# A change to a kernel

A Trainium2 kernel in Tile for eight cores. Each change is traced through the code before it is run; then its result is given, and at the end why.

## The inputs

From the reference program:

~~~python
kernel_name = 'mk_xattn_seq_d1_seqx_r2_51e4e8'
~~~

The reference program's inputs, by name, type and shape, before any split over the cores:

~~~text
x: bfloat16 [4, 2048, 640]
ctx_768: bfloat16 [4, 154, 384]
L0_xattn_Wq: bfloat16 [640, 640]
L0_xattn_Wk: bfloat16 [384, 640]
L0_xattn_Wv: bfloat16 [384, 640]
L0_xattn_Wq_ca: bfloat16 [4, 640]
L0_xattn_Wk_ca: bfloat16 [384, 640]
L0_xattn_Wv_ca: bfloat16 [384, 640]
L0_xattn_Wout: bfloat16 [640, 640]
L0_xattn_b_out: bfloat16 [640]
~~~

## The kernel

This version passes the check below.

~~~python
import ml_dtypes
import numpy as np
from concourse import mybir, bass
from concourse.libnrt import PhysicalAddress, get_dma_mask_from_physical, logical_to_physical_core_id
BATCH = ("core_a", "core_b")
F32 = mybir.dt.float32
BF = mybir.dt.bfloat16
ALU = mybir.AluOpType
AX = mybir.AxisListType
ACTF = mybir.ActivationFunctionType
H, NH, D, SK, CAD, S = 640, 8, 80, 150, 384, 2048
SC = float(1.0 / np.sqrt(80.0))
CQ = 193
PAIRS = [(j, h) for j in range(5) for h in range(NH) if max(128 * j, D * h) < min(128 * j + 128, D * h + D)]
JH = [[h for (jj, h) in PAIRS if jj == j] for j in range(5)]
JOFF = [PAIRS.index((j, JH[j][0])) for j in range(5)]
def input_shard_spec():
    return {"x": (BATCH, None, None), "ctx_768": (BATCH, None, None)}
def _consts():
    p = np.arange(128)
    m = np.zeros((128, 5, 8), np.float32)
    for j in range(5):
        for h in range(8):
            v = 128 * j + p - D * h
            m[:, j, h] = (v >= 0) & (v < D)
    mask2 = np.stack([((p // 4) % 8) == h for h in range(8)], 1).astype(np.float32)
    sel = np.zeros((128, 128), np.float32)
    for t in range(4):
        sel[t] = (p % 4) == t
    cb = np.concatenate([np.eye(128, dtype=np.float32), sel, m.reshape(128, 40), mask2], 1).astype(ml_dtypes.bfloat16)
    idx = np.linspace(0, CAD - 1, S).astype(np.int64)
    e = np.zeros((2, 98, 1024), np.float32)
    for half in range(2):
        for t in range(1024):
            w = t // 512
            c = idx[1024 * half + t] - 191 * half - 95 * w
            e[half, c, t] = 1.0
    return cb, e.astype(ml_dtypes.bfloat16)
def kernel(tc, ins, outs):
    nc = tc.nc
    out = outs[0]
    x, ctx = ins["x"], ins["ctx_768"]
    W = {k: ins["L0_xattn_" + k][:] if k == "b_out" else ins["L0_xattn_" + k][:, :] for k in ("Wq", "Wk", "Wv", "Wq_ca", "Wk_ca", "Wv_ca", "Wout", "b_out")}
    cb, e = _consts()
    id_d = nc.inline_tensor(np.eye(128, dtype=np.float32), name="const_i")
    cb_d = nc.inline_tensor(cb, name="const_b")
    e_d = nc.inline_tensor(e, name="const_e")
    pid = nc.sync.partition_id()
    half = nc.sync.snap(pid % 2)
    big = tc.sbuf_pool(name="big", bufs=1)
    work = tc.sbuf_pool(name="work", bufs=2)
    psA = tc.psum_pool(name="psA", bufs=2)
    psB = tc.psum_pool(name="psB", bufs=3)
    psU = tc.psum_pool(name="psU", bufs=1)
    with big as bp, work as wp, psA as pa, psB as pb, psU as pu:
        T = lambda shape, dt, name: bp.tile(shape, dt, name=name)
        NT = 8
        y = [T([128, H], BF, f"y{i}") for i in range(NT)]
        EN = mybir.EngineType
        early = tc.sbuf_pool(name="early", bufs=1)
        ep = early.__enter__()
        T2 = lambda shape, dt, name: ep.tile(shape, dt, name=name)
        ctx1 = T2([128, CAD], BF, "ctx1")
        ctx2 = T2([26, CAD], BF, "ctx2")
        can = T2([4, CAD], BF, "can")
        wqca = T2([4, H], BF, "wqca")
        cbt = T([128, cb.shape[1]], BF, "cbt")
        et = T([98, 1024], BF, "et")
        xT = T2([128, 5, S], BF, "xT")
        wq = T2([128, 5, H], BF, "wq")
        wqT = T2([128, 5, H], BF, "wqT")
        wk = T2([128, 3, H], BF, "wk")
        wv = T2([128, 3, H], BF, "wv")
        wkca = T2([128, 3, H], BF, "wkca")
        wvca = T2([128, 3, H], BF, "wvca")
        wo = T([128, 5, H], BF, "wo")
        xb = T([128, NT, H], BF, "xb")
        bb = T([128, H], BF, "bb")
        wz = T2([128, 512], BF, "wz")
        def wload(eng, t, w):
            eng.dma_start(out=t[:], in_=w.rearrange("(k p) f -> p k f", p=128))
        tok0 = [half * 1024, half * 1024 + 512, 1024 - half * 1024, 1536 - half * 1024]
        def xtload(g):
            nc.sync.dma_start_transpose(out=xT[:, :, 512 * g:512 * g + 512], in_=x[0, bass.ds(tok0[g], 512), :])
        manual = tc.manual_schedule(engines={EN.PE, EN.Activation, EN.DVE, EN.Pool, EN.SP})
        manual.__enter__()
        idf_t = T([128, 128], F32, "idf")
        idf = idf_t[:]
        nc.scalar.dma_start(out=cbt[:], in_=cb_d[:, :])
        nc.scalar.dma_start(out=wqca[:], in_=W["Wq_ca"])
        nc.scalar.dma_start(out=can[:], in_=ctx[0, 150:154, :])
        xtload(0)
        nc.scalar.dma_start(out=ctx1[:], in_=ctx[0, 0:128, :])
        nc.scalar.dma_start(out=ctx2[:], in_=ctx[0, 128:154, :])
        wload(nc.scalar, wq, W["Wq"])
        halfv = nc.vector.snap(nc.vector.partition_id() % 2)
        xtload(1)
        nc.sync.dma_start_transpose(out=wqT[:], in_=W["Wq"])
        xtload(2)
        xtload(3)
        nc.sync.dma_start(out=et[:], in_=e_d[bass.ds(half, 1), :, :].squeeze(0))
        nc.sync.dma_start(out=xb[:], in_=x[0, bass.ds(half * 1024, 1024), :].rearrange("(t p) f -> p t f", p=128))
        nc.sync.dma_start(out=idf, in_=id_d[:, :])
        nc.sync.dma_start(out=bb[:], in_=W["b_out"].partition_broadcast(128))
        wload(nc.sync, wo, W["Wout"])
        mask1 = cbt[:, 256:296].rearrange("p (j h) -> p j h", h=8)
        mask2 = cbt[:, 296:304]
        idb = cbt[:, 0:128]
        sel = cbt[0:4, 128:256]
        bank = lambda dt=F32, nm="pb": pb.tile([128, 512 if dt == F32 else 1024], dt, name="pb")
        nc.vector.memset(wz[:], 0.0)
        dummy = wp.tile([128, 1], F32, name="dummy")
        nc.scalar.activation(dummy[:], wz[:, 0:1], ACTF.Exp)
        encT = T2([128, 3, 288], BF, "encT")
        caT = T2([128, 3, 160], BF, "caT")
        xbt = T2([128, 16, 8, 32], BF, "xbt")
        vz = T([128, 10, 160], BF, "vz")
        pp = [T([128, 8, 160], BF, f"pp{i}") for i in range(2)]
        nc.gpsimd.memset(encT[:, :, 144:160], 0.0)
        nc.gpsimd.memset(caT[:], 0.0)
        nc.gpsimd.memset(xbt[:], 0.0)
        nc.gpsimd.memset(xbt[:, :, :, 24:25], 1.0)
        nc.gpsimd.memset(vz[:], 0.0)
        for t in pp:
            nc.gpsimd.memset(t[:, :, 150:160], 0.0)
        ps = bank()
        for i in range(8):
            nc.tensor.matmul(ps[:], wz[:, 0:128], wz[:], start=True, stop=True)
        ps = bank(BF)
        for j in range(5):
            nc.tensor.transpose(ps[:, 4 * j:4 * j + 4], wqca[:, 128 * j:128 * j + 128], idb[0:4, 0:4])
        wbd = T2([128, 5, 8, 4], BF, "wbd")
        nc.vector.tensor_tensor(
            wbd[:], ps[:, 0:20].rearrange("p (j t) -> p j t", t=4).unsqueeze(2).to_broadcast([128, 5, 8, 4]),
            mask1.unsqueeze(3).to_broadcast([128, 5, 8, 4]), ALU.mult)
        ps = bank()
        nc.tensor.matmul(ps[:, 0:CAD], sel, can[:], start=True, stop=True)
        psca = ps
        cabd = T2([128, 8, CQ], BF, "cabd")
        def cabuild(h0, h1):
            nc.vector.tensor_tensor(
                cabd[:, h0:h1], psca[:, bass.ds(halfv * 191, CQ)].unsqueeze(1).to_broadcast([128, h1 - h0, CQ]),
                mask2[:, h0:h1].unsqueeze(2).to_broadcast([128, h1 - h0, CQ]), ALU.mult)
        cabd2 = cabd[:].rearrange("p h c -> p (h c)")
        mu = T([128, 1], F32, "mu")
        kp = T([128, 4, 128], BF, "kp")
        qT = T([128, 5, 1024], BF, "qT")
        pca = {}
        def enctr():
            ps = bank(BF)
            ps3 = ps[:, 0:480].rearrange("p (k c) -> p k c", c=160)
            for k in range(3):
                nc.tensor.transpose(ps3[:, k, 0:128], ctx1[:, 128 * k:128 * k + 128], idb)
                nc.tensor.transpose(ps3[:, k, 128:154], ctx2[:, 128 * k:128 * k + 128], idb[0:26, 0:26])
            nc.vector.tensor_copy(encT[:, :, 0:150], ps3[:, :, 0:150])
            nc.vector.tensor_copy(caT[:, :, 150:154], ps3[:, :, 150:154])
            nc.vector.tensor_copy(encT[:, :, 160:288], encT[:, :, 0:128])
        def kprime(g):
            ps = bank()
            for k in range(5):
                for q in range(4):
                    nc.tensor.matmul(ps[32 * q:32 * q + 32, 0:128], wbd[:, k].rearrange("p h t -> p (h t)"),
                                     xT[:, k, 512 * g + 128 * q:512 * g + 128 * q + 128],
                                     start=(k == 0), stop=(k == 4), skip_group_check=True)
            if g == 0:
                for k in range(5):
                    for q in range(4):
                        nc.tensor.matmul(ps[32 * q:32 * q + 32, 128:129], wbd[:, k].rearrange("p h t -> p (h t)"),
                                         xT[:, k, 0:1], start=False, stop=(k == 4), skip_group_check=True)
                nc.vector.tensor_scalar(kp[:, g, :], ps[:, 0:128], ps[:, 128:129], SC, op0=ALU.subtract, op1=ALU.mult)
                nc.vector.tensor_copy(mu[:], ps[:, 128:129])
                return
            nc.vector.tensor_scalar(kp[:, g, :], ps[:, 0:128], mu[:], SC, op0=ALU.subtract, op1=ALU.mult)
        def quad(g, hp):
            if hp == 0:
                pca[g] = ep.tile([128, 4, 8 * CQ], BF, name="pca", bufs=3)
            t = pca[g]
            ss = [pa.tile([128, 2, 512], F32, name="s") for _ in range(2)]
            for q in range(4):
                nc.tensor.matmul(ss[q // 2][:, q % 2, 0:2 * CQ], kp[32 * q:32 * q + 32, g, :],
                                 cabd2[32 * q:32 * q + 32, 2 * CQ * hp:2 * CQ * hp + 2 * CQ], start=True, stop=True)
            for a in range(2):
                nc.scalar.activation(t[:, 2 * a:2 * a + 2, 2 * CQ * hp:2 * CQ * hp + 2 * CQ], ss[a][:, :, 0:2 * CQ], ACTF.Exp)
        def qproj(g, m, eng=None):
            ps = bank()
            for k in range(5):
                nc.tensor.matmul(ps[:], wq[:, k, 128 * m:128 * m + 128], xT[:, k, 512 * g:512 * g + 512],
                                 start=(k == 0), stop=(k == 4))
            if eng is None:
                nc.vector.tensor_copy(qT[:, m, 512 * g:512 * g + 512], ps[:])
            else:
                nc.scalar.copy(qT[:, m, 512 * g:512 * g + 512], ps[:])
        u = pu.tile([128, 512], F32, name="u")
        def xbproj(g):
            for a in range(2):
                ps = bank()
                p4 = ps[:].rearrange("p (t h x) -> p t h x", t=2, h=8)
                for t in range(2):
                    kt = 4 * g + 2 * a + t
                    for j in range(5):
                        n = len(JH[j])
                        nc.tensor.matmul(p4[:, t, JH[j][0]:JH[j][0] + n, 0:24], xT[:, j, 128 * kt:128 * kt + 128],
                                         bbk[:, JOFF[j]:JOFF[j] + n, :],
                                         start=(t == 0 and j == 0), stop=(j == 4), skip_group_check=True)
                nc.vector.tensor_copy(xbt[:, 4 * g + 2 * a:4 * g + 2 * a + 2, :, 0:24], p4[:, :, :, 0:24])
        def capv(g):
            for q in range(4):
                kt = 4 * g + q
                for h in range(8):
                    r = 32 * (h % 4)
                    nc.tensor.matmul(u[r:r + 32, CQ * (h // 4):CQ * (h // 4) + CQ], xbt[:, kt, h, :],
                                     pca[g][:, q, CQ * h:CQ * h + CQ],
                                     start=(kt == 0 and h < 4), stop=(kt == 15), skip_group_check=True)
        kb = T([128, 12, SK], BF, "kb")
        def kproj(j0, j1):
            ps = bank()
            for j in range(j0, j1):
                for k in range(3):
                    nc.tensor.matmul(ps[:, SK * (j - j0):SK * (j - j0) + SK], wk[:, k, 128 * j:128 * j + 128], encT[:, k, 0:SK],
                                     start=(j == j0 and k == 0), stop=(k == 2), skip_group_check=True)
            for j in range(j0, j1):
                n = len(JH[j])
                nc.vector.scalar_tensor_tensor(
                    kb[:, JOFF[j]:JOFF[j] + n, :], ps[:, SK * (j - j0):SK * (j - j0) + SK].unsqueeze(1).to_broadcast([128, n, SK]), SC,
                    mask1[:, j, JH[j][0]:JH[j][0] + n].unsqueeze(2).to_broadcast([128, n, SK]), op0=ALU.mult, op1=ALU.mult)
        k2 = T([128, 5, 4], F32, "k2")
        k2d = T([128, 5, 3], F32, "k2d")
        k2b = T([128, 5, 8, 3], BF, "k2b")
        bbk = T([128, 12, 24], BF, "bbk")
        def k2proj():
            ps = bank()
            pk = ps[:, 0:20].rearrange("p (j t) -> p j t", t=4)
            for j in range(5):
                for k in range(3):
                    nc.tensor.matmul(pk[:, j, :], wkca[:, k, 128 * j:128 * j + 128], caT[:, k, 150:154],
                                     start=(j == 0 and k == 0), stop=(k == 2), skip_group_check=True)
            nc.vector.tensor_scalar_mul(k2[:], pk, SC)
            nc.vector.tensor_tensor(k2d[:], k2[:, :, 0:3], k2[:, :, 3:4].to_broadcast([128, 5, 3]), ALU.subtract)
            nc.vector.tensor_tensor(k2b[:], k2d[:].unsqueeze(2).to_broadcast([128, 5, 8, 3]),
                                    mask1.unsqueeze(3).to_broadcast([128, 5, 8, 3]), ALU.mult)
        def bproj():
            ps = bank()
            pbm = ps[:, 0:120].rearrange("p (j x) -> p j x", x=24)
            for jo in range(5):
                for j in range(5):
                    nc.tensor.matmul(pbm[:, jo, :], wqT[:, j, 128 * jo:128 * jo + 128], k2b[:, j].rearrange("p h t -> p (h t)"),
                                     start=(jo == 0 and j == 0), stop=(j == 4), skip_group_check=True)
            for j in range(5):
                n = len(JH[j])
                nc.vector.tensor_tensor(
                    bbk[:, JOFF[j]:JOFF[j] + n, :], pbm[:, j, :].unsqueeze(1).to_broadcast([128, n, 24]),
                    mask1[:, j, JH[j][0]:JH[j][0] + n].unsqueeze(2).to_broadcast([128, n, 24]), ALU.mult)
        VC = [sorted({(128 * c) // 160, (128 * c + 127) // 160}) for c in range(10)]
        def vproj(cs, eng):
            ps = bank()
            off, cps = 0, []
            for c in cs:
                n = 80 * len(VC[c])
                st = (128 * c) % 160
                h0 = VC[c][0]
                for k in range(3):
                    nc.tensor.matmul(ps[:, off:off + n], encT[:, k, st:st + 128], wv[:, k, 80 * h0:80 * h0 + n],
                                     start=(c == cs[0] and k == 0), stop=(k == 2), skip_group_check=True)
                split = 160 - st if st else 128
                for i, h in enumerate(VC[c]):
                    lo, hi = (0, min(split, 128)) if i == 0 else (split, 128)
                    r = lo
                    while r < hi:
                        step = min(hi - r, {0: 128, 32: 32, 64: 64, 96: 32}[r])
                        cps.append((r, step, c, 80 * i, off + 80 * i))
                        r += step
                off += n
            for r, step, c, o, po in cps:
                if eng == "act":
                    nc.scalar.copy(vz[r:r + step, c, o:o + 80], ps[r:r + step, po:po + 80])
                else:
                    nc.vector.tensor_copy(vz[r:r + step, c, o:o + 80], ps[r:r + step, po:po + 80])
        v2 = T([128, 2, 4, 80], BF, "v2")
        def v2proj():
            for a in range(2):
                ps = bank()
                for k in range(3):
                    nc.tensor.matmul(ps[:, 0:320], caT[:, k, 26:154], wvca[:, k, 320 * a:320 * a + 320], start=(k == 0), stop=(k == 2))
                nc.vector.tensor_copy(v2[96:128, a].rearrange("p h d -> p (h d)"), ps[96:128, 0:320])
        def v2place():
            for h in range(4):
                c, r = divmod(160 * h + 150, 128)
                nc.sync.dma_start(out=vz[r:r + 4, c::5, 0:80], in_=v2[124:128, :, h, :])
        def warm(n):
            ps = bank()
            for i in range(n):
                nc.tensor.matmul(ps[:], wz[:, 0:128], wz[:], start=True, stop=True)
        p2e = T([128, NT, 8, 4], F32, "p2e")
        s4 = T([98, 2, 8, 4], F32, "s4")
        nc.vector.memset(s4[:], 0.0)
        def expand():
            ps = bank()
            for i in range(NT):
                nc.tensor.matmul(ps[:, 32 * i:32 * i + 32], et[:, 128 * i:128 * i + 128], p2[:, i // 4, :],
                                 start=(i == 0), stop=True, skip_group_check=True)
            nc.vector.tensor_copy(p2e[:].rearrange("p i h t -> p (i h t)"), ps[:, 0:256])
        st = {}
        def score(i, a):
            tk = slice(128 * i, 128 * i + 128)
            if a == 0:
                st[i] = dict(nm=wp.tile([128, 8], F32, name="nm"), l=wp.tile([128, 8], F32, name="l"), rl=wp.tile([128, 8], F32, name="rl"),
                             PT=wp.tile([128, 10, 128], BF, name="PT"), O=wp.tile([128, 8, 80], BF, name="O"), OT=wp.tile([128, 5, 128], BF, name="OT"))
            nm, l = st[i]["nm"], st[i]["l"]
            s = pa.tile([128, 2, 512], F32, name="s")
            for b in range(2):
                hp = 2 * a + b
                ops = []
                for j in range(5):
                    hs = [h for h in JH[j] if h // 2 == hp]
                    if hs:
                        ops.append((j, hs))
                ops.sort(key=lambda z: -len(z[1]))
                for n_, (j, hs) in enumerate(ops):
                    o = SK * (hs[0] - 2 * hp)
                    nc.tensor.matmul(s[:, b, o:o + SK * len(hs)], qT[:, j, tk],
                                     kb[:, PAIRS.index((j, hs[0])):PAIRS.index((j, hs[0])) + len(hs), :],
                                     start=(n_ == 0), stop=(n_ == len(ops) - 1), skip_group_check=True)
            nc.vector.tensor_reduce(nm[:, 4 * a:4 * a + 4], s[:, :, 0:300].rearrange("p b (h k) -> p b h k", k=SK), AX.X, ALU.max, negate=True)
            st[i][a] = s
        def expo(i, a):
            P, nm, l, s = pp[i % 2], st[i]["nm"], st[i]["l"], st[i][a]
            for k in range(4):
                h = 4 * a + k
                nc.scalar.activation(P[:, h, 0:SK], s[:, k // 2, SK * (k % 2):SK * (k % 2) + SK], ACTF.Exp,
                                     bias=nm[:, h:h + 1], accum_out=l[:, h:h + 1])
        def pca_(i, a):
            P, l = pp[i % 2], st[i]["l"]
            hs = slice(4 * a, 4 * a + 4)
            nc.gpsimd.tensor_tensor(P[:, hs, 150:154], p2e[:, i, hs, :], l[:, hs].unsqueeze(2).to_broadcast([128, 4, 4]), ALU.mult)
        def ptr(i, a):
            PT = st[i]["PT"]
            Pf = pp[i % 2][:].rearrange("p h k -> p (h k)")
            ps = bank(BF)
            for c in range(5):
                cc_ = 5 * a + c
                nc.tensor.transpose(ps[:, 128 * c:128 * c + 128], Pf[:, 128 * cc_:128 * cc_ + 128], idb)
            if a:
                nc.vector.tensor_copy(PT[:, 5:10, :].rearrange("p c t -> p (c t)"), ps[:, 0:640])
            else:
                nc.scalar.copy(PT[:, 0:5, :].rearrange("p c t -> p (c t)"), ps[:, 0:640])
        def pv(i, a):
            PT, O, rl, l = st[i]["PT"], st[i]["O"], st[i]["rl"], st[i]["l"]
            ps = bank()
            for c in range(5 * a, 5 * a + 5):
                n = 80 * len(VC[c])
                o = 80 * (VC[c][0] - 4 * a)
                nc.tensor.matmul(ps[:, o:o + n], PT[:, c, :], vz[:, c, 0:n], start=(c == 5 * a), stop=(c == 5 * a + 4), skip_group_check=True)
            if a == 0:
                nc.vector.reciprocal(rl[:], l[:])
            nc.vector.tensor_tensor(O[:, 4 * a:4 * a + 4, :], ps[:, 0:320].rearrange("p (h d) -> p h d", d=80),
                                    rl[:, 4 * a:4 * a + 4].unsqueeze(2).to_broadcast([128, 4, 80]), ALU.mult)
        def otr(i):
            O, OT = st[i]["O"], st[i]["OT"]
            Of = O[:].rearrange("p h d -> p (h d)")
            ps = bank(BF)
            for j in range(5):
                nc.tensor.transpose(ps[:, 128 * j:128 * j + 128], Of[:, 128 * j:128 * j + 128], idb)
            nc.vector.tensor_copy(OT[:].rearrange("p c t -> p (c t)"), ps[:, 0:640])
        def wout(i, a):
            OT = st[i]["OT"]
            ps = pu.tile([128, 512], F32, name="u") if a else bank()
            for j in range(5):
                nc.tensor.matmul(ps[:, 0:320], OT[:, j, :], wo[:, j, 320 * a:320 * a + 320], start=(j == 0), stop=(j == 4))
            nc.vector.tensor_tensor(y[i][:, 320 * a:320 * a + 320], ps[:, 0:320], xb[:, i, 320 * a:320 * a + 320], ALU.add)
        warm(1)
        cabuild(0, 2)
        kprime(0)
        warm(2)
        quad(0, 0)
        cabuild(2, 4)
        cabuild(4, 6)
        cabuild(6, 8)
        wload(nc.scalar, wkca, W["Wk_ca"])
        enctr()
        warm(2)
        quad(0, 1)
        wload(nc.scalar, wk, W["Wk"])
        qproj(0, 0)
        quad(0, 2)
        wload(nc.scalar, wvca, W["Wv_ca"])
        qproj(0, 1)
        quad(0, 3)
        wload(nc.scalar, wv, W["Wv"])
        kprime(1)
        qproj(0, 2)
        quad(1, 0)
        qproj(0, 3)
        quad(1, 1)
        k2proj()
        qproj(0, 4)
        quad(1, 2)
        bproj()
        qproj(1, 0)
        quad(1, 3)
        xbproj(0)
        kprime(2)
        qproj(1, 1)
        quad(2, 0)
        capv(0)
        kproj(0, 3)
        quad(2, 1)
        xbproj(1)
        v2proj()
        quad(2, 2)
        capv(1)
        kprime(3)
        kproj(3, 5)
        quad(2, 3)
        xbproj(2)
        vproj((3, 4), "dve")
        quad(3, 0)
        vproj((8, 9), "dve")
        capv(2)
        quad(3, 1)
        xbproj(3)
        vproj((0, 1, 2), "dve")
        quad(3, 2)
        nc.gpsimd.tensor_tensor(xb[:], xb[:], bb[:].unsqueeze(1).to_broadcast([128, NT, H]), ALU.add)
        qproj(1, 2)
        quad(3, 3)
        vproj((5, 6, 7), "act")
        v2place()
        score(0, 0)
        capv(3)
        us = [T2([128, CQ], F32, f"us{a}") for a in range(2)]
        rl2 = T([98, 2, 8], F32, "rl2")
        prod = T2([98, 2, 8, 24], F32, "prod")
        m2 = T([98, 2, 8], F32, "m2")
        e4 = T([98, 2, 8, 4], F32, "e4")
        l2 = T([98, 2, 8], F32, "l2")
        p2 = T([98, 2, 32], BF, "p2")
        nc.vector.tensor_copy(us[0][:], u[:, 0:CQ])
        nc.scalar.copy(us[1][:], u[:, CQ:2 * CQ])
        expo(0, 0)
        score(0, 1)
        tp = pb.tile([128, 512], F32, name="pb")
        for a in range(2):
            for w in range(2):
                nc.tensor.transpose(tp[0:98, 256 * w + 128 * a:256 * w + 128 * a + 128], us[a][:, 95 * w:95 * w + 98], idf)
        tv = tp[0:98, :].rearrange("p (w h x) -> p w h x", w=2, h=8)
        nc.vector.reciprocal(rl2[:], tv[:, :, :, 24])
        nc.vector.tensor_tensor(prod[:], tv[:, :, :, 0:24], rl2[:].unsqueeze(3).to_broadcast([98, 2, 8, 24]), ALU.mult)
        nc.vector.tensor_reduce(s4[:, :, :, 0:3], prod[:].rearrange("p w h (y t) -> p w y t h", t=3), AX.X, ALU.add)
        nc.vector.tensor_reduce(m2[:], s4[:], AX.X, ALU.max)
        nc.vector.tensor_tensor(e4[:], s4[:], m2[:].unsqueeze(3).to_broadcast([98, 2, 8, 4]), ALU.subtract)
        expo(0, 1)
        nc.scalar.activation(e4[:], e4[:], ACTF.Exp)
        qproj(1, 3, "act")
        score(1, 0)
        qproj(1, 4, "act")
        expo(1, 0)
        nc.vector.tensor_reduce(l2[:], e4[:], AX.X, ALU.add)
        nc.vector.reciprocal(l2[:], l2[:])
        nc.vector.tensor_tensor(p2[:].rearrange("p w (h t) -> p w h t", t=4), e4[:], l2[:].unsqueeze(3).to_broadcast([98, 2, 8, 4]), ALU.mult)
        expand()
        pca_(0, 0)
        pca_(0, 1)
        early.__exit__(None, None, None)
        late = tc.sbuf_pool(name="late", bufs=1)
        lp = late.__enter__()
        evA = [lp.tile([128, 3, H], BF, name=f"evA{i}") for i in range(NT)]
        evB = [lp.tile([128, 4, H], BF, name=f"evB{i}") for i in range(NT)]
        ov = out.rearrange("b (h t p) f -> p t (b h) f", h=2, p=128)
        with tc.collective(replica_groups=[list(range(8))], shared_outs=[t[:] for t in evA + evB], sems=2 * NT) as cc:
            def send(i, c0, c1, sA, sB):
                for arm in tc.SwitchCoreId([EN.Pool], n=512):
                    rank = arm.logical % 8
                    tgt = logical_to_physical_core_id(arm.logical - rank, arm.node_id_4, trn_type="TRN2")
                    pa_ = PhysicalAddress.from_phys(tgt)
                    if rank == 0:
                        if i == 0:
                            cc.wait_entry_barrier(synchronizes=[t[:] for t in evA + evB])
                        cc.wait_inc(sA, 3 * 16, acquire=[evA[i][:, :, c0:c1]])
                        cc.wait_inc(sB, 4 * 8, acquire=[evB[i][:, :, c0:c1]])
                    else:
                        dst = evA[i][:, rank - 1, c0:c1] if rank < 4 else evB[i][:, rank - 4, c0:c1]
                        cc.remote_dma(dst, y[i][:, c0:c1], remote_sem=sA if rank < 4 else sB, pid=pa_.pnc, routing_id=pa_.rid,
                                      dma_engine_mask=get_dma_mask_from_physical(arm.pa.phys, tgt))
                nc.sync.dma_start(out=ov[:, i, 0, c0:c1], in_=y[i][:, c0:c1], cond=(pid == 0))
                nc.sync.dma_start(out=ov[:, i, 1:4, c0:c1], in_=evA[i][:, :, c0:c1], cond=(pid == 0))
                nc.sync.dma_start(out=ov[:, i, 4:8, c0:c1], in_=evB[i][:, :, c0:c1], cond=(pid == 0))
            for i in range(NT + 1):
                n, m = i + 1 < NT, i >= 1
                if n and i:
                    score(i + 1, 0)
                if i < NT:
                    ptr(i, 0)
                if n:
                    if i:
                        expo(i + 1, 0)
                    pca_(i + 1, 0)
                if i < NT:
                    ptr(i, 1)
                if m:
                    otr(i - 1)
                if n:
                    score(i + 1, 1)
                    expo(i + 1, 1)
                    pca_(i + 1, 1)
                if i < NT:
                    pv(i, 0)
                    pv(i, 1)
                if m:
                    wout(i - 1, 0)
                    wout(i - 1, 1)
                    send(i - 1, 0, 640, cc.sems[2 * i - 2], cc.sems[2 * i - 1])
        manual.__exit__(None, None, None)
        late.__exit__(None, None, None)
~~~

## The check

Each version is built for the chip and then run in the instruction-level simulator with its race detector on. The run must end, and the outputs must be finite and agree with the reference within bounds. A version can fail by a data race, a semaphore race, a deadlock, NaN or inf, wrong values, a read of memory that it has not written, or a refusal by the build. The simulator fills memory that was never written with NaN and refuses most reads of bytes that still belong to an earlier tile. Tile gives a tile its slot at its first write; tiles of one tag take their slots in the order in which the code first writes them, while other ready work may be reordered; a deadlock over slots is found when the kernel is built.

## Change 1, to the kernel above

~~~diff
--- before.py
+++ after.py
@@ -42,7 +42,8 @@
     x, ctx = ins["x"], ins["ctx_768"]
     W = {k: ins["L0_xattn_" + k][:] if k == "b_out" else ins["L0_xattn_" + k][:, :] for k in ("Wq", "Wk", "Wv", "Wq_ca", "Wk_ca", "Wv_ca", "Wout", "b_out")}
     cb, e = _consts()
-    id_d = nc.inline_tensor(np.eye(128, dtype=np.float32), name="const_i")
+    grp = np.repeat(np.eye(32, dtype=np.float32), 4, axis=0)
+    id_d = nc.inline_tensor(np.concatenate([np.eye(128, dtype=np.float32), grp], 1), name="const_i")
     cb_d = nc.inline_tensor(cb, name="const_b")
     e_d = nc.inline_tensor(e, name="const_e")
     pid = nc.sync.partition_id()
@@ -84,8 +85,8 @@
             nc.sync.dma_start_transpose(out=xT[:, :, 512 * g:512 * g + 512], in_=x[0, bass.ds(tok0[g], 512), :])
         manual = tc.manual_schedule(engines={EN.PE, EN.Activation, EN.DVE, EN.Pool, EN.SP})
         manual.__enter__()
-        idf_t = T([128, 128], F32, "idf")
-        idf = idf_t[:]
+        idf_t = T([128, 160], F32, "idf")
+        idf = idf_t[:, 0:128]
         nc.scalar.dma_start(out=cbt[:], in_=cb_d[:, :])
         nc.scalar.dma_start(out=wqca[:], in_=W["Wq_ca"])
         nc.scalar.dma_start(out=can[:], in_=ctx[0, 150:154, :])
@@ -100,7 +101,7 @@
         xtload(3)
         nc.sync.dma_start(out=et[:], in_=e_d[bass.ds(half, 1), :, :].squeeze(0))
         nc.sync.dma_start(out=xb[:], in_=x[0, bass.ds(half * 1024, 1024), :].rearrange("(t p) f -> p t f", p=128))
-        nc.sync.dma_start(out=idf, in_=id_d[:, :])
+        nc.sync.dma_start(out=idf_t[:], in_=id_d[:, :])
         nc.sync.dma_start(out=bb[:], in_=W["b_out"].partition_broadcast(128))
         wload(nc.sync, wo, W["Wout"])
         mask1 = cbt[:, 256:296].rearrange("p (j h) -> p j h", h=8)
@@ -367,6 +368,53 @@
             for j in range(5):
                 nc.tensor.matmul(ps[:, 0:320], OT[:, j, :], wo[:, j, 320 * a:320 * a + 320], start=(j == 0), stop=(j == 4))
             nc.vector.tensor_tensor(y[i][:, 320 * a:320 * a + 320], ps[:, 0:320], xb[:, i, 320 * a:320 * a + 320], ALU.add)
+        LIMIT = -1.0
+        camax = T2([128, 1], F32, "camax")
+        kmax = T2([128, 1], F32, "kmax")
+        okf = T2([1, 2], F32, "okf")
+        oki = T2([1, 1], mybir.dt.int32, "oki")
+        def guard():
+            nc.vector.tensor_reduce(kmax[:], kp[:].rearrange("p g k -> p (g k)"), AX.X, ALU.max, apply_absolute_value=True)
+            nc.vector.tensor_tensor(kmax[:], kmax[:], camax[:], ALU.mult)
+            ps = bank()
+            nc.tensor.matmul(ps[0:1, 0:32], kmax[:], idf_t[:, 128:160], start=True, stop=True)
+            nc.vector.tensor_reduce(okf[:, 0:1], ps[0:1, 0:32], AX.X, ALU.max)
+            nc.vector.tensor_scalar(oki[:], okf[:, 0:1], LIMIT, None, op0=ALU.is_le)
+        mx4 = T2([98, 4], F32, "mx4")
+        mx1 = T2([98, 1], F32, "mx1")
+        nmB = T2([98, 2, 128], BF, "nmB")
+        pex = T2([128, CQ], BF, "pex")
+        cah = T2([128, CQ], BF, "cah")
+        kpg = T2([128, 128], BF, "kpg")
+        xbh = T2([128, 4, 32], BF, "xbh")
+        def exact(tp):
+            tph = tp[0:98, :].rearrange("p (w h x) -> p w h x", w=2, h=8)
+            with tc.For_i(0, 8) as h:
+                nc.vector.tensor_copy(cah[:], cabd[:, bass.ds(h, 1), :].squeeze(1))
+                for w in range(2):
+                    for q in range(4):
+                        ps = bank()
+                        nc.tensor.matmul(ps[0:98, :], cah[32 * q:32 * q + 32, 95 * w:95 * w + 98],
+                                         kp[32 * q:32 * q + 32].rearrange("p g k -> p (g k)"), start=True, stop=True)
+                        nc.vector.tensor_reduce(mx4[:, q:q + 1], ps[0:98, :], AX.X, ALU.max)
+                    nc.vector.tensor_reduce(mx1[:], mx4[:], AX.X, ALU.max, negate=True)
+                    nc.vector.tensor_copy(nmB[:, w, :], mx1[:].to_broadcast([98, 128]))
+                acc = bank()
+                nc.tensor.matmul(acc[0:98, 0:64], wz[:, 0:98], wz[:, 0:64], start=True, stop=False, skip_group_check=True)
+                with tc.For_i(0, 4) as g:
+                    nc.vector.tensor_copy(kpg[:], kp[:, bass.ds(g, 1), :].squeeze(1))
+                    nc.vector.tensor_copy(xbh[:], xbt[:, bass.ds(g * 4, 4), bass.ds(h, 1), :].squeeze(2))
+                    for q in range(4):
+                        ps = bank()
+                        nc.tensor.matmul(ps[:, 0:CQ], kpg[32 * q:32 * q + 32, :], cah[32 * q:32 * q + 32, :],
+                                         start=True, stop=False, skip_group_check=True)
+                        nc.tensor.matmul(ps[:, 0:98], nmB[:, 0, :], idb[0:98, 0:98], start=False, stop=False, skip_group_check=True)
+                        nc.tensor.matmul(ps[:, 98:CQ], nmB[:, 1, :], idb[0:98, 3:98], start=False, stop=True, skip_group_check=True)
+                        nc.scalar.activation(pex[:], ps[:, 0:CQ], ACTF.Exp)
+                        for w in range(2):
+                            nc.tensor.matmul(acc[0:98, 32 * w:32 * w + 32], pex[:, 95 * w:95 * w + 98], xbh[:, q, :],
+                                             start=False, stop=False, skip_group_check=True)
+                nc.vector.tensor_copy(tph[:, :, bass.ds(h, 1), :].squeeze(2), acc[0:98, 0:64].rearrange("p (w x) -> p w x", w=2))
         warm(1)
         cabuild(0, 2)
         kprime(0)
@@ -375,6 +423,7 @@
         cabuild(2, 4)
         cabuild(4, 6)
         cabuild(6, 8)
+        nc.vector.tensor_reduce(camax[:], psca[:, 0:CAD], AX.X, ALU.max, apply_absolute_value=True)
         wload(nc.scalar, wkca, W["Wk_ca"])
         enctr()
         warm(2)
@@ -412,6 +461,7 @@
         kproj(3, 5)
         quad(2, 3)
         xbproj(2)
+        guard()
         vproj((3, 4), "dve")
         quad(3, 0)
         vproj((8, 9), "dve")
@@ -422,11 +472,13 @@
         quad(3, 2)
         nc.gpsimd.tensor_tensor(xb[:], xb[:], bb[:].unsqueeze(1).to_broadcast([128, NT, H]), ALU.add)
         qproj(1, 2)
+        ok = nc.values_load(oki[:], engines=[EN.PE, EN.Activation, EN.DVE], skip_runtime_bounds_check_because="0/1 flag, only compared")
         quad(3, 3)
         vproj((5, 6, 7), "act")
         v2place()
         score(0, 0)
         capv(3)
+        expo(0, 0)
         us = [T2([128, CQ], F32, f"us{a}") for a in range(2)]
         rl2 = T([98, 2, 8], F32, "rl2")
         prod = T2([98, 2, 8, 24], F32, "prod")
@@ -435,13 +487,16 @@
         l2 = T([98, 2, 8], F32, "l2")
         p2 = T([98, 2, 32], BF, "p2")
         nc.vector.tensor_copy(us[0][:], u[:, 0:CQ])
-        nc.scalar.copy(us[1][:], u[:, CQ:2 * CQ])
-        expo(0, 0)
+        nc.vector.tensor_copy(us[1][:], u[:, CQ:2 * CQ])
         score(0, 1)
         tp = pb.tile([128, 512], F32, name="pb")
         for a in range(2):
             for w in range(2):
                 nc.tensor.transpose(tp[0:98, 256 * w + 128 * a:256 * w + 128 * a + 128], us[a][:, 95 * w:95 * w + 98], idf)
+        with tc.If(ok >= 1, preferred_fallthrough_block=False) as safe:
+            pass
+        with safe.Else():
+            exact(tp)
         tv = tp[0:98, :].rearrange("p (w h x) -> p w h x", w=2, h=8)
         nc.vector.reciprocal(rl2[:], tv[:, :, :, 24])
         nc.vector.tensor_tensor(prod[:], tv[:, :, :, 0:24], rl2[:].unsqueeze(3).to_broadcast([98, 2, 8, 24]), ALU.mult)
~~~

### Trace

**1. The diff, in order.**
- `id_d` gains a 32-column block `grp`. `idf_t` becomes [128,160] fp32, `idf` its first 128 columns, and one DMA fills all 160.
- New early-pool tiles: `camax`, `kmax`, `okf`, `oki`, `mx4`, `mx1`, `nmB`, `pex`, `cah`, `kpg`, `xbh`.
- `guard()`: DVE reductions, one fp32 matmul into a "pb" bank, and a flag in `oki`.
- `exact(tp)`: two nested dynamic loops over PE, DVE and ScalarE. It takes "pb" banks and rewrites `tp`.
- `camax` reads `psca` after `cabuild(6, 8)`.
- `guard()` is called after `xbproj(2)`. `values_load` of `oki` comes before `quad(3, 3)`.
- `expo(0, 0)` moves ahead of the `us` copies, and the copy into `us[1]` moves to DVE.
- An `If` with an empty body, and an `Else` that calls `exact(tp)`, stand before `tv`.

**2. Identity tile.** `np.repeat(np.eye(32), 4, axis=0)` is [128,32], so the concatenation is [128,160]. The DMA `out=idf_t[:], in_=id_d[:, :]` matches it. The transposes still read columns 0 to 127, and `guard` reads 128 to 159, all written by that DMA.

**3. camax.** The matmul `ps[:, 0:CAD], sel, can[:]` writes columns 0 to 383 on 128 partitions, so `psca[:, 0:CAD]` is fully written. Could the bank already belong to another tile? The new read is an access of the same tile, so the release follows it. Between `psca` and this read the code takes banks for `warm(1)`, `kprime(0)` and `warm(2)`. With `psca` held, two other slots serve them. `kprime` frees its slot after DVE work that precedes `cabuild(2, 4)`, and nothing there needs `camax`.

**4. guard.** `kprime(0..3)` have all been issued, so all 512 columns of `kp` per partition are written. `kmax` is [128,1] and the rhs [128,32], so the result is [1,32]: sums over four neighbouring partitions. Both operands are fp32. `okf[:, 0:1]` is written before it is read; column 1 is never used. The flag is `okf <= -1.0`. The values are absolute maxima multiplied and summed, so they are at least 0 and the flag is 0. `If(ok >= 1)` is therefore never taken, and `Else` runs every time. The output rests on `exact`.

**5. exact, maximum pass, h = 0.** `cah` is [128,193] from `cabd`. For w = 0, q = 0: lhsT `cah[0:32, 0:98]`, rhs `kp[0:32]` viewed as [32,512], output [98,512] fp32, exactly one 2 KiB bank. For w = 1, q = 3: partitions 96 to 127 and columns 95 to 192, the last column of `cah`. Both operands start at the same partition. `mx4[:, 0..3]` is filled before `mx1`, and `nmB[:, w, :]` holds the negated maximum of context column 95w + partition, for all 2048 tokens.

**6. exact, exponent pass.** For g = 0, q = 0, `ps[:, 0:193]` takes the scores with start=True. The second matmul adds `nmB[:, 0, :]` through `idb[0:98, 0:98]`: out[k, c] = -max of c for c = 0 to 97. The third adds to columns 98 to 192, which is 95 columns, through `idb[0:98, 3:98]`, also 95 columns: c = 98 picks row 3, context column 98. Column 192 picks row 97, context column 192. The alignment is right.

The start=True write set the bits over these columns, so both later writes add. The bf16 rounding of the maximum is the same for every token of a column, so it cancels in the division by entry 24.

**7. Row tiles in one bank.** The first matmul uses rows 32q to 32q+31, the next two rows 0 to 97, all into one bank. Is this a collision of two PE writes? The Trainium skill's PSUM page reports the collision for different row tiles of one tiling mode. Here a 32-row tile is followed by a matmul covering a larger row span. For q = 0 to 2 the later operand overlaps the same rows; for q = 3 it uses rows 96 and 97. These are not two disjoint tiles of one mode, and the TensorE page says matmuls start and complete in program order. This remains the least certain point.

**8. acc.** The zero matmul `acc[0:98, 0:64]` has start=True and clears the bank's bits on all four quadrants that M = 98 touches. Then 16 tiles × 2 matmuls per h add into columns 0 to 31 and 32 to 63. None carries stop=True; that PSUM page says the last flag has no observable effect. Token tile 4g+q pairs `kpg[32q..]` with `xbh[:, q, :]` from `xbt[:, 4g..4g+3, h, :]`; at g = 3, q = 3 that is tile 15. All 32 entries were written by the memsets and `xbproj(0..3)`, entry 24 being 1.

**9. Slots.** The "pb" tag has 3. `tp` holds one, since `tv` is read afterwards. In the maximum pass `ps` alternates between the other two. Then `acc` takes one and the inner `ps` the last. Does PE wait on itself? The inner `ps` is freed by the ScalarE Exp into `pex`, which needs only matmuls already issued, so one slot is enough. The banks are 3 + 2×2 + 1 = 8, unchanged.

**10. Write-back.** `tph[:, :, h, :]` is [98,2,32] with fp32 words, and `acc` viewed as w, x has the same shape. h = 0 to 7 replaces all 512 columns of `tp` on 98 partitions. `u` was laid out as 32·(h%4)+x with a = h//4, so (w, h, x) is the same order. `nc.vector.reciprocal(rl2[:], tv[:, :, :, 24])` then divides by a positive sum.

**11. Flag and control flow.** `values_load` names PE, Activation and DVE, and the instructions in `exact` use exactly these. The dynamic slices `bass.ds(h, 1)` and `bass.ds(g, 1)` occur only in DVE copies. `oki` is written in `guard`, well before the load, and the dependency is tracked. How the builder combines a loop's all-engine barrier with a branch whose flag three engines hold is not shown. That is left open, with no printed line against it.

**12. Moved lines.** `expo(0, 0)` needs `score(0, 0)`, issued before it. `us[1]` is now read from `u` by DVE, after `us[0]` on that engine; `capv(3)` precedes both. The transposes read both copies. `pp[0]` is untouched in between.

**13. Space.** The new tiles are about 2 KiB per partition. The large ones (`xT` 20 KiB, `pca` 37 KiB, the rest) leave the total well below the usable 208 KiB, and all new tiles live in `early`, which closes after `exact`.

**14. Weighing.** No certain fault was found. The forced path recomputes the same ratios with a per-column shift, and every operand is written before use. The riskiest new access is the mixed-row accumulation into `ps`, closed by in-order PE matmuls and the start=True write over all 193 columns. The nested loops under `Else` remain as a builder risk. The forecast is a pass.

Verdict before the run: it passes the check (chance of passing: 64 in 100).

### Result

The version deadlocked.

~~~text
concourse.bass_interp.DeadlockException: Deadlock detected!
Tile pb_1013 (needed by I-999, BassTileLoopBlock from kernel.py::404) is waiting for a slot of tag 'pb' (without tag= or offset=, a tile's tag is its name) of pool 'psB' (bufs=3); only 2 of that tag's slots are held (by pb_950, pb_997), but this control-flow block can't start until as many are free as its body uses.
If the tiles on a line above must be live at the same time, raise bufs= for their tag or give some of them another tag.
Core 0, ins I-1041, InstTensorCopy from kernel.py::417 deadlocked waiting for instruction I-1039, InstMatmult from kernel.py::415 to complete in instruction I-1041
Core 0, ins I-1041, InstTensorCopy from kernel.py::417 deadlocked waiting for instruction I-1040, InstMatmult from kernel.py::415 to complete in instruction I-1041
Core 0, ins I-1041, InstTensorCopy from kernel.py::417 deadlocked waiting for instruction I-999, BassTileLoopBlock from kernel.py::404 to start in instruction I-1041
Core 0, ins I-6467, BassTileRelease from test.py::544 deadlocked waiting for instruction I-1022, InstMatmult from kernel.py::411 to complete in instruction I-6467
Core 0, ins I-6467, BassTileRelease from test.py::544 deadlocked waiting for instruction I-1015, InstMatmult from kernel.py::411 to complete in instruction I-6467
Core 0, ins I-6467, BassTileRelease from test.py::544 deadlocked waiting for instruction I-1030, InstMatmult from kernel.py::412 to complete in instruction I-6467
Core 0, ins I-6467, BassTileRelease from test.py::544 deadlocked waiting for instruction I-1023, InstMatmult from kernel.py::412 to complete in instruction I-6467
Core 0, ins I-6467, BassTileRelease from kernels/test_tile_
~~~

## Why change 1 failed

Another version passed the same check. Against the failing version:

~~~diff
--- before.py
+++ after.py
@@ -472,7 +472,7 @@
         quad(3, 2)
         nc.gpsimd.tensor_tensor(xb[:], xb[:], bb[:].unsqueeze(1).to_broadcast([128, NT, H]), ALU.add)
         qproj(1, 2)
-        ok = nc.values_load(oki[:], engines=[EN.PE, EN.Activation, EN.DVE], skip_runtime_bounds_check_because="0/1 flag, only compared")
+        ok = nc.values_load(oki[:], engines=[EN.PE, EN.Activation, EN.DVE, EN.Pool, EN.SP], skip_runtime_bounds_check_because="0/1 flag, only compared")
         quad(3, 3)
         vproj((5, 6, 7), "act")
         v2place()
@@ -489,7 +489,7 @@
         nc.vector.tensor_copy(us[0][:], u[:, 0:CQ])
         nc.vector.tensor_copy(us[1][:], u[:, CQ:2 * CQ])
         score(0, 1)
-        tp = pb.tile([128, 512], F32, name="pb")
+        tp = pu.tile([128, 512], F32, name="u")
         for a in range(2):
             for w in range(2):
                 nc.tensor.transpose(tp[0:98, 256 * w + 128 * a:256 * w + 128 * a + 128], us[a][:, 95 * w:95 * w + 98], idf)
~~~

The message names I-999, the loop block `with tc.For_i(0, 4) as g:`, waiting for pb_1013 of tag 'pb', whose pool has `bufs=3`. Two slots are held. They are likely `tp` (pb_950) and `acc` (pb_997), since `tp = pb.tile([128, 512], F32, name="pb")` and `acc = bank()` are the tag's tiles live across that loop.

One slot is left. The message says that this control-flow block can't start "until as many are free as its body uses". The body takes `ps = bank()` for each of four q. The message does not print the required number. One free slot was too few, and the passing version, with two free, starts, so the need was two.

Neither holder can let go. `acc` is read by the copy into `tph` (I-1041), which waits for I-999 to start. `tp` is written by that same copy and read through the view `tv` after the branch. The block therefore waits for slots that only work behind it can free.

The repair line `tp = pu.tile([128, 512], F32, name="u")` moves `tp` to the single slot of tag 'u', so only `acc` holds a 'pb' slot at the loop. That slot is available: `u` is last read by the two `us` copies, which the transposes need, and `wout` takes 'u' only later. The banks stay at 3 + 4 + 1 = 8. This cures the cycle.

On a chip. The build stops while the instructions are being ordered, so no program exists and nothing reaches a chip.

The trace in hindsight. Step 9 went wrong. It counted the holders correctly, `tp` and `acc`, and then closed with "so one slot is enough". That assumed the body gets slots instruction by instruction, as straight-line code does. The inner `ps` sits inside `with tc.For_i(0, 4) as g:`, and a loop block must have enough slots free for its body as a whole before it starts. The printed code showed `bufs=3`, two tiles live across the loop and four `bank()` calls in the body, which left one slot for a body that takes several.

Step 13 is loose: `pca` is 3 × 12,352 = 37,056 bytes, about 36.2 KiB rather than 37 KiB, and the total was never formed.

Step 7's doubt about mixed row spans did not show: those lines stand unchanged in the passing version, which settles nothing for silicon. Step 11 left the branch and the flag's engines open; the message does not mention them. The passing version also adds `EN.Pool, EN.SP` to `values_load`. That line takes and frees no 'pb' slot, so it plays no part in this deadlock, but whether the flag held on three engines would have passed is not shown. Step 11's match of those three engines to the instructions in `exact` was too narrow a test, since a loop's default back edge is a barrier of all engines.

To carry over. When a pool tile is kept live across a Tile loop whose body takes tiles of the same tag, count the slots free at the loop's entry against what the body needs as one block, not against what its instructions could manage one at a time.
